# A change to a kernel

A Trainium2 kernel in raw Bass. Each change is traced through the code before it is run; then its result is given, and at the end why.

## The inputs

From the reference program:

~~~python
kernel_name = 'mk_gnn_preln_d4_gnn_r64_4bbb54'
~~~

The reference program's inputs, by name, type and shape:

~~~text
x: float32 [100000, 16]
src: int32 [50000]
dst: int32 [50000]
edge_attr_16: float32 [50000, 16]
edge_type_8: int32 [50000]
edge_type_90: int32 [50000]
edge_weight: float32 [50000]
L0_gnn_W1: float32 [16, 96]
L0_gnn_a_src1: float32 [3, 32]
L0_gnn_a_dst1: float32 [3, 32]
L0_gnn_b1: float32 [96]
L0_gnn_W2: float32 [96, 32]
L0_gnn_a_src2: float32 [1, 32]
L0_gnn_a_dst2: float32 [1, 32]
L0_gnn_b2: float32 [32]
L0_gnn_Wf: float32 [32, 16]
L0_gnn_bf: float32 [16]
L1_gnn_W1: float32 [8, 16, 32]
L1_gnn_root1: float32 [16, 32]
L1_gnn_b1: float32 [32]
L1_gnn_W2: float32 [8, 32, 16]
L1_gnn_root2: float32 [32, 16]
L1_gnn_b2: float32 [16]
L3_gnn_Ws: float32 [16, 16]
L3_gnn_Wa: float32 [1, 48]
L3_gnn_weight: float32 [30, 16, 16]
L3_gnn_w_comp: float32 [90, 30]
~~~

## The kernel

This version passes the check below. Parts that the changes do not touch are left out, as marked.

~~~python
from contextlib import ExitStack
import concourse.bass as bass
from concourse import mybir
ALU = mybir.AluOpType
ACT = mybir.ActivationFunctionType
F32 = mybir.dt.float32
F16 = mybir.dt.float16
I32 = mybir.dt.int32
U32 = mybir.dt.uint32
AX_X = mybir.AxisListType.X
P = 128
FEAT = 16
HEADS1, CH = 3, 32
HID = HEADS1 * CH
NREL, RELS, BASES = 8, 90, 30
C = 800
# ... lines 17 to 32 left out
        self.engine, self.sem, self.n = engine, sem, 0
# ... lines 34 to 37 left out
def hold(engine, sem, value):
    engine.wait_ge(sem, value)
    engine.nop(nofuse=True)
BATCH = 8
def paced(engine, landing, s, first=0):
# ... lines 43 to 53 left out
def gnn_kernel(nc, x, src, dst, edge_attr_16, edge_type_8, edge_type_90, edge_weight,
# ... lines 55 to 91 left out
    with ExitStack() as top:
# ... lines 93 to 98 left out
        before = sb("before", [P, P])
# ... lines 100 to 104 left out
        w1_dense = sb("w1_dense", [P, 8, HID])
# ... lines 106 to 120 left out
        earlier = sb("earlier", [P, 4, P], ctx=sorting)
# ... lines 122 to 131 left out
        with ExitStack() as ctx:
            def tmp(name, shape, dt=F32):
                return sb(name, shape, dt, ctx)
# ... lines 135 to 184 left out
            with nc.Block() as block:
# ... lines 186 to 255 left out
                def _(dve):
# ... lines 257 to 290 left out
                    v.tensor_tensor(w1_dense[:], bcast(w1_rep[:].unsqueeze(1), [P, 8, HID]),
# ... lines 292 to 332 left out
                    for k in range(3):
                        col = 1664 + FEAT * k
                        nc.tensor.matmul(ps[:, col:col + FEAT], wa_wide[:, k], ws_sb[:], start=True, stop=True)
                    nc.tensor.matmul(ps[0:RELS, 2048:2048 + FEAT * FEAT], comp_t[:],
                                     basis[:].rearrange("b i o -> b (i o)"), start=True, stop=True).then_inc(s_prods, 1)
                @block.scalar
                def _(act):
                    MANY = EP // 16 * 16
                    assert EREST % 8 == 0
                    act.wait_ge(s_cleared, 1)
                    for to, frm, landed in ((edge_i[:, 1], dst, s_edges), (edge_i[:, 0], src, s_edges),
                                            (edge_i[:, 2], edge_type_8, s_edges), (edge_i[:, 3], edge_type_90, s_edges),
                                            (weight, edge_weight, s_fields)):
                        by_row = frm[0:EP * T].rearrange("(p t) -> p t", t=T)
                        act.dma_start(to[0:MANY, :], by_row[0:MANY]).then_inc(landed, 16)
                        act.dma_start(to[MANY:EP, :], by_row[MANY:EP]).then_inc(landed, 16)
                        act.dma_start(to[EP:EP + 1, 0:EREST].rearrange("p (a t) -> p a t", a=8),
                                      frm[EP * T:E].rearrange("(p a t) -> p a t", p=1, a=8)).then_inc(landed, 16)
                    by_row = edge_attr_16[0:EP * T].rearrange("(p t) f -> p t f", t=T)
                    act.dma_start(attr[0:MANY], by_row[0:MANY]).then_inc(s_fields, 16)
                    act.dma_start(attr[MANY:EP], by_row[MANY:EP]).then_inc(s_fields, 16)
                    act.dma_start(attr[EP:EP + 1, 0:EREST].rearrange("p (a t) f -> p a (t f)", a=8),
                                  edge_attr_16[EP * T:E].rearrange("(p a t) f -> p a (t f)", p=1, a=8)
                                  ).then_inc(s_fields, 16)
                    act.wait_ge(s_rows_t, 1)
                    nc.scalar.copy(rows[:], ps[0:QT, 0:512].rearrange("q (k p) -> q k p", p=P)).then_inc(s_rows, 1)
                    act.wait_ge(s_rows_t, 2)
                    nc.scalar.copy(rows16[:], ps[0:QT, 512:1024].rearrange("q (k p) -> q k p", p=P)).then_inc(s_rows, 1)
                    act.wait_ge(s_prods, 1)
                    nc.scalar.copy(w_flat[:], ps[0:RELS, 2048:2048 + FEAT * FEAT].rearrange("r (i o) -> r i o", o=FEAT)
                                   ).then_inc(s_flat, 1)
        def ln_front(step, rows_in, t):
            v = nc.vector
            step.link(v.tensor_reduce(t["sum"], rows_in, AX_X, ALU.add))
            step.link(v.scalar_tensor_tensor(t["cent"], bcast(t["sum"].unsqueeze(2), rows_in.shape), -1.0 / FEAT,
                                             rows_in, ALU.mult, ALU.add))
            step.link(v.tensor_tensor(t["sq"], t["cent"], t["cent"], ALU.mult))
            step.link(v.tensor_reduce(t["var"], t["sq"], AX_X, ALU.add))
            return v.tensor_scalar(t["var"], t["var"], 1.0 / FEAT, EPS, ALU.mult, ALU.add)
        def ln_back(step, rows_out, t):
            v = nc.vector
            step.link(v.reciprocal(t["root"], t["root"]))
            return v.scalar_tensor_tensor(rows_out, t["cent"], 0.0, bcast(t["root"].unsqueeze(2), rows_out.shape),
                                          ALU.max, ALU.mult)
        def ln_buffers(ctx, q, tag, sets=1):
            made = []
            cent = sb(f"{tag}_ln_cent", [P, sets, q, FEAT], F32, ctx)
            sq = sb(f"{tag}_ln_sq", [P, q, FEAT], F32, ctx)
            small = sb(f"{tag}_ln_small", [P, sets, 3, q], F32, ctx)
            for b in range(sets):
                made.append({"sum": small[:, b, 0], "var": small[:, b, 1], "root": small[:, b, 2],
                             "cent": cent[:, b], "sq": sq[:]})
            return made
        with ExitStack() as ctx:
            def tmp(name, shape, dt=F32):
                return sb(f"a_{name}", shape, dt, ctx)
            def sem(name):
                return semaphore(ctx, f"a_{name}")
            TB = 7
            NB = T // TB
            Q = 80
            ND = C // Q
            COLS = Q * FEAT
            SUB = 16
            NSUB = C // SUB
            assert T - 2 * NB <= 6 * NSUB
            PER = Q // SUB
            hi = tmp("hi", [P, 2, TB, 2, P], F16)
            lo = tmp("lo", [P, 2, TB, LO], F16)
            cnt = tmp("cnt", [P, C])
            zero = tmp("zero", [P, C])
            start = tmp("start", [P, C])
            base_i = tmp("base_i", [P, 1], I32)
            base_f = tmp("base_f", [P, 1])
            qi = tmp("qi", [P, C], I32)
            qf = tmp("qf", [P, C])
            rem = tmp("rem", [P, C])
            off = tmp("off", [P, C])
            where = tmp("where", [P, C])
            home = tmp("home", [P, C])
# ... lines 413 to 419 stand in the diff
            row2 = tmp("row2", [P, 2, SUB, GAT2])
            t = ln_buffers(ctx, Q, "a", 2)
            ps = psum_all(ctx, "ps_a")
            counts = ps[:, 0:1024].rearrange("p (j z) -> p j z", z=512)[:, :, 0:LO]
            onehot_ok, hist_ok, total_ok, base_ok = sem("onehot_ok"), sem("hist_ok"), sem("total_ok"), sem("base_ok")
            FLIP, SCORE, UP = 1024, 1280, 1536
            ps_o = ps[:, 0:1024].rearrange("p (a z) -> p a z", z=512)[:, :, 0:8 * (CH + 2)].rearrange(
                "p a (n w) -> p a n w", w=CH + 2)
            home_ok, x_clear, step_s = sem("home_ok"), sem("x_clear"), sem("step")
            x_in, out_s = [sem("x_in0"), sem("x_in1")], [sem("out0"), sem("out1")]
            var_ok, root_ok, norm_ok, flip_ok, copy_ok = (sem(n) for n in ("var", "root", "norm", "flip", "copy"))
            score_ok, scored, row_ok, up_ok, exp_ok, act_ok, down_ok, row2_ok = (
                sem(n) for n in ("score", "scored", "row", "up", "exp", "act", "down", "row2"))
            out2_s = [sem("out2_0"), sem("out2_1")]
            gat_in = [sem(f"gat_in{n}") for n in range(T // BATCH)]
            with nc.Block() as block:
                @block.gpsimd
                def _(pool):
                    nc.gpsimd.iota(home[:], pattern=[[1, C]], base=SLOTS, channel_multiplier=ROWS,
                                   allow_small_or_imprecise_dtypes=True).then_inc(home_ok, 1)
                    for s in range(T):
                        part, turn_no = divmod(s - 2 * NB, 6)
                        joins = 4 * part + (0, 1, 1, 2, 3, 3)[turn_no]
                        if part < 0 and s % 2 == 0 and s >= 4:
                            hold(pool, hist_ok, s // 2 - 1)
                        elif joins > 0 and turn_no not in (2, 5):
                            hold(pool, act_ok, joins)
                        pool.indirect_dma_start(pay[:, s, 8:PAY], None, x,
                                                bass.IndirectOffsetOnAxis(gidx[:, s:s + 1], 0)
                                                ).then_inc(gat_in[s // BATCH], 16)
                    all_landed(pool, gat_in, 0, T)
                @block.vector
                def _(dve):
                    v = nc.vector
                    step = Steps(dve, step_s)
                    v.memset(zero[:], 0.0)
                    v.memset(xin[96:P], 0.0).then_inc(x_clear, 1)
                    for k in range(NB):
                        b = k % 2
                        if k >= 2:
                            hold(dve, hist_ok, k - 1)
                        for s in range(TB):
                            e = k * TB + s
                            v.tensor_scalar(hi[:, b, s], iota_hi[:], h_f[:, e:e + 1], None, ALU.is_equal)
                            last = v.tensor_scalar(lo[:, b, s], iota_lo[:], lo_f[:, e:e + 1], None, ALU.is_equal)
                        last.then_inc(onehot_ok, 1)
                    dve.wait_ge(hist_ok, NB)
                    step.link(v.tensor_copy(cnt[:].rearrange("p (j z) -> p j z", z=LO), counts))
                    step.link(v.tensor_tensor_scan(start[:], cnt[:], zero[:], 0.0, ALU.add, ALU.add))
                    v.tensor_copy(base_f[:], start[:, C - 1:C]).then_inc(total_ok, 1)
                    dve.wait_ge(base_ok, 1)
                    step.link(v.tensor_copy(base_i[:], ps[:, 1024:1025]))
                    step.link(v.tensor_copy(base_f[:], base_i[:]))
                    step.link(v.tensor_tensor(start[:], start[:], cnt[:], ALU.subtract))
                    step.link(v.tensor_scalar(start[:], start[:], base_f[:], None, ALU.add))
                    v.tensor_copy(plane[:, 0], start[:])
                    step.link(v.scalar_tensor_tensor(rem[:], start[:], -1.0, cnt[:], ALU.add, ALU.add))
                    step.link(v.tensor_scalar(qi[:], rem[:], 1.0 / T, None, ALU.mult))
                    step.link(v.tensor_copy(qf[:], qi[:]))
                    step.link(v.scalar_tensor_tensor(rem[:], qf[:], -float(T), rem[:], ALU.mult, ALU.add))
                    step.link(v.tensor_scalar(off[:], rem[:], 0.0, None, ALU.is_lt))
                    step.link(v.tensor_tensor(qf[:], qf[:], off[:], ALU.subtract))
                    step.link(v.scalar_tensor_tensor(rem[:], off[:], float(T), rem[:], ALU.mult, ALU.add))
                    step.link(v.tensor_scalar(off[:], rem[:], float(T), None, ALU.is_ge))
                    step.link(v.tensor_tensor(qf[:], qf[:], off[:], ALU.add))
                    step.link(v.scalar_tensor_tensor(rem[:], off[:], -float(T), rem[:], ALU.mult, ALU.add))
                    step.link(v.scalar_tensor_tensor(off[:], qf[:], float(T), start[:], ALU.mult, ALU.is_ge))
                    step.link(v.tensor_scalar(where[:], rem[:], -1.0, float(EXT), ALU.mult, ALU.add))
                    step.link(v.tensor_tensor(where[:], where[:], off[:], ALU.mult))
                    step.link(v.tensor_tensor(where[:], where[:], rem[:], ALU.add))
                    step.link(v.scalar_tensor_tensor(where[:], qf[:], float(ROWS), where[:], ALU.mult, ALU.add))
                    dve.wait_ge(home_ok, 1)
                    step.link(v.tensor_tensor(where[:], where[:], home[:], ALU.subtract))
                    step.link(v.scalar_tensor_tensor(where[:], cnt[:], 0.0, where[:], ALU.is_gt, ALU.mult))
                    step.link(v.tensor_tensor(where[:], where[:], home[:], ALU.add))
                    def front(k):
                        dve.wait_ge(x_in[k % 2], 16 * (k // 2 + 1))
                        ln_front(step, xin[:, k % 2], t[k % 2]).then_inc(var_ok, 1)
                    def back(k):
                        b = k % 2
                        if k >= 2:
                            dve.wait_ge(out_s[b], 16 * (k // 2))
                            dve.wait_ge(flip_ok, PER * (k - 1))
                        hold(dve, root_ok, k + 1)
                        view = norm[:, b].rearrange("p (q f) -> p q f", f=FEAT)
                        ln_back(step, view, t[b]).then_inc(norm_ok, 1)
                        v.tensor_copy(row[:, b, :, GAT1 - 1:GAT1], where[:, k * Q:(k + 1) * Q].unsqueeze(2))
                        hold(dve, norm_ok, k + 1)
                        v.tensor_copy(row[:, b, :, 0:FEAT], view).then_inc(row_ok, 1)
                    const = bcast(w2_const[:].unsqueeze(1).unsqueeze(1), [P, 2, 8, CH + 2])
                    def send(n):
                        b = n % 2
                        hold(dve, down_ok, n + 1)
                        if n >= 2:
                            hold(dve, out2_s[b], 16 * (n // 2))
                        v.tensor_tensor(row2[:, b].rearrange("p (a n) w -> p a n w", n=8), ps_o[:, :, :, 0:GAT2],
                                        const[:, :, :, 0:GAT2], ALU.add).then_inc(row2_ok, 1)
                    front(0)
                    back(0)
                    for n in range(NSUB):
                        k = n // PER
                        for u in range(4):
                            hold(dve, exp_ok, 4 * n + u + 1)
                            v.scalar_tensor_tensor(act_t[:, u], ex[:, u], 1.0, pos[:, u], ALU.min, ALU.add
                                                   ).then_inc(act_ok, 1)
                            if u == 0 and n:
                                send(n - 1)
                        if k + 1 < ND:
                            if n % PER == 1:
                                front(k + 1)
                            if n % PER == 2:
                                back(k + 1)
                    send(NSUB - 1)
                @block.tensor
                def _(pe):
                    mm = nc.tensor.matmul
                    for k in range(NB):
                        hold(pe, onehot_ok, k + 1)
                        for s in range(TB):
                            for j in range(2):
                                last = mm(ps[:, 512 * j:512 * j + LO], hi[:, k % 2, s, j], lo[:, k % 2, s],
                                          start=(k == 0 and s == 0), stop=(k == NB - 1 and s == TB - 1))
                        last.then_inc(hist_ok, 1)
                    hold(pe, total_ok, 1)
                    mm(ps[:, 1024:1025], later[:], base_f[:], start=True, stop=True).then_inc(base_ok, 1)
                    def flip(n):
                        k = n // PER
                        hold(pe, norm_ok, k + 1)
                        if n:
                            hold(pe, copy_ok, n)
                        for g in range(2):
                            c0 = P * (2 * (n % PER) + g)
                            last = nc.tensor.transpose(ps[:, FLIP + P * g:FLIP + P * (g + 1)],
                                                       norm[:, k % 2, c0:c0 + P], ident[:])
                        last.then_inc(flip_ok, 1)
                    def score(n):
# ... lines 556 to 562 stand in the diff
                        if u == 0:
# ... lines 564 to 579 stand in the diff
                            hold(pe, act_ok, 4 * n + u + 1)
                            for m in range(4):
                                node = 8 * (m % 2) + 2 * u + m // 2
                                last = mm(ps_o[:, node // 8, node % 8], act_t[:, u, P * m:P * (m + 1)], w2_ext[:],
                                          start=True, stop=True)
                            if u == 3:
                                last.then_inc(down_ok, 1)
                            if n + 1 < NSUB:
                                up(n + 1, u)
                        if n + 1 < NSUB:
                            score(n + 1)
                @block.scalar
# ... lines 592 to 600 stand in the diff
                        if k >= 2 and n % PER == 0:
                            act.wait_ge(out_s[k % 2], 16 * (k // 2))
                        view = ps[:, SCORE:SCORE + 6 * SUB].rearrange("p (q s) -> p q s", s=6)
                        c0 = SUB * (n % PER)
                        nc.scalar.copy(row[:, k % 2, c0:c0 + SUB, FEAT:FEAT + HEADS1], view[:, :, 0:HEADS1]
                                       ).then_inc(scored, 1)
                    def root(k):
                        hold(act, var_ok, k + 1)
# ... lines 609 to 614 stand in the diff
                            hold(act, up_ok, 4 * n + u + 1)
                            view = ps[0:HID, UP + 512 * u:UP + 512 * (u + 1)]
# ... lines 617 to 625 stand in the diff
                @block.sync
                def _(sp):
                    def load(k):
                        if k >= 2:
                            hold(sp, var_ok, k - 1)
                        sp.dma_start(xin[0:NPART, k % 2], x.rearrange("(p c) f -> p c f", c=C)[:, k * Q:(k + 1) * Q, :]
                                     ).then_inc(x_in[k % 2], 16)
                    sp.wait_ge(x_clear, 1)
                    load(0)
                    load(1)
                    for n in range(NSUB):
                        k = n // PER
                        if n % PER == PER - 1:
                            hold(sp, scored, n + 1)
                            hold(sp, row_ok, k + 1)
                            sp.dma_start(t_gat1.rearrange("(p c) f -> p c f", c=C)[:, k * Q:(k + 1) * Q, :], row[:, k % 2]
                                         ).then_inc(out_s[k % 2], 16)
                            if k + 2 < ND:
                                load(k + 2)
                        hold(sp, row2_ok, n + 1)
                        sp.dma_start(columns_of(t_gat2, SLOTS + SUB * n, SUB), row2[:, n % 2]).then_inc(out2_s[n % 2], 16)
                    for b in range(2):
                        sp.wait_ge(out_s[b], 16 * (ND // 2))
                        sp.wait_ge(out2_s[b], 16 * (NSUB // 2))
        with ExitStack() as ctx:
            def tmp(name, shape, dt=F32):
                return sb(f"c_{name}", shape, dt, ctx)
            def sem(name):
                return semaphore(ctx, f"c_{name}")
            TG = 4
            NGRP = T // TG
            W = TG * P
            hi = tmp("hi", [P, 2, TG, 2, P], F16)
            lo = tmp("lo", [P, 2, TG, LO], F16)
            apart = tmp("apart", [P, 2, W])
            hit = tmp("hit", [P, 2, 2, W])
            rows_d = tmp("rows_d", [P, 4, W])
            rows_h = tmp("rows_h", [P, 2, W], F16)
            junk = tmp("junk", [P, TG, W])
            junk2 = tmp("junk2", [P, TG, LO])
            found = tmp("found", [P, 2, 2, TG])
            pos = tmp("pos", [P, T], I32)
            ps = psum_all(ctx, "ps_c")
            table = ps[:, 0:1024].rearrange("p (j z) -> p j z", z=512)[:, :, 0:LO]
            rows_in = [sem(f"rows_in{n}") for n in range(4)]
            hrow_in = [sem(f"hrow_in{n}") for n in range(2)]
            hit_ok, onehot_ok, dup_ok, apart_ok, plane_ok = (sem(n) for n in ("hit", "onehot", "dup", "apart", "plane"))
            look_ok, used_ok, table_ok, pos_ok, sent = (sem(n) for n in ("look", "used", "table", "pos", "sent"))
            with nc.Block() as block:
                @block.sync
                def _(sp):
                    for g in range(NGRP):
                        if g >= 4:
                            hold(sp, dup_ok, g - 3)
                        sp.dma_start(rows_d[:, g % 4], row_dst[TG * g:TG * (g + 1)].rearrange("s j -> (s j)")
                                     .partition_broadcast(P)).then_inc(rows_in[g % 4], 16)
                        if g >= 2:
                            hold(sp, hit_ok, g - 1)
                        sp.dma_start(rows_h[:, g % 2], row_h[TG * g:TG * (g + 1)].rearrange("s j -> (s j)")
                                     .partition_broadcast(P)).then_inc(hrow_in[g % 2], 16)
                @block.gpsimd
                def _(pool):
                    for g in range(NGRP):
                        hold(pool, pos_ok, g + 1)
                        for s in range(TG):
                            e = TG * g + s
                            pool.indirect_dma_start(t_sort, bass.IndirectOffsetOnAxis(pos[:, e:e + 1], 0),
                                                    pay[:, e, :], None).then_inc(sent, 16)
                    pool.wait_ge(sent, 16 * T)
                @block.scalar
                def _(act):
                    def hits(g):
                        b = g % 2
                        hold(act, hrow_in[b], 16 * (g // 2 + 1))
                        if g:
                            hold(act, hit_ok, g)
                        for j in range(2):
                            last = nc.scalar.activation(apart[:, j], rows_h[:, b], ACT.Square, bias=h_away[:, j:j + 1])
                        last.then_inc(apart_ok, 1)
                        if g >= 2:
# ... lines 706 to 711 left out
                    for g in range(NGRP - 1):
# ... lines 713 to 716 left out
                        nc.scalar.copy(plane[:, (g + 1) % 2].rearrange("p (j z) -> p j z", z=LO), table
# ... lines 718 to 754 left out
                def _(pe):
                    mm = nc.tensor.matmul
                    for j in range(2):
                        mm(ps[:, 512 * j:512 * j + LO], ident[:], plane[:, 0, LO * j:LO * (j + 1)],
                           start=True, stop=True, skip_group_check=True)
                    for g in range(NGRP):
# ... lines 761 to 763 left out
                        if g < NGRP - 1:
                            hold(pe, onehot_ok, g + 1)
                            for s in range(TG):
                                for j in range(2):
                                    last = mm(ps[:, 512 * j:512 * j + LO], hi[:, b, s, j], lo[:, b, s],
# ... lines 769 to 771 left out
                        for s in range(TG):
# ... lines 773 to 776 left out
                            for j in range(2):
                                last = mm(ps[:, bank:bank + LO], hit[:, b, j, P * s:P * (s + 1)],
# ... lines 779 to 808 left out
        with ExitStack() as ctx:
            def tmp(name, shape, dt=F32):
                return sb(f"k_{name}", shape, dt, ctx)
# ... lines 812 to 815 left out
            COLS = Q * FEAT
# ... lines 817 to 826 left out
            norm_t = tmp("norm_t", [P, COLS])
# ... lines 828 to 832 left out
            var_ok, root_ok, norm_ok, flip_ok, copy_ok, prod_ok = (sem(n) for n in (
                "var", "root", "norm", "flip", "copy", "prod"))
            score_ok, x_in = sem("score"), sem("x_in")
            gat_in = [sem(f"gat_in{n}") for n in range(EARLY // BATCH)]
            with nc.Block() as block:
# ... lines 838 to 858 left out
                def _(dve):
# ... lines 860 to 905 left out
                    dve.wait_ge(score_ok, 2 * ND)
# ... lines 907 to 909 left out
                def _(pe):
                    mm = nc.tensor.matmul
# ... lines 912 to 914 left out
                    for k in range(ND):
                        hold(pe, norm_ok, k + 1)
                        if k:
                            hold(pe, copy_ok, k)
# ... lines 919 to 923 left out
                        hold(pe, copy_ok, k + 1)
                        if k:
                            hold(pe, score_ok, 2 * k)
                        for g in range(NG):
                            last = mm(ps[:, 1536 + 48 * g:1584 + 48 * g], norm_t[:, P * g:P * (g + 1)],
# ... lines 929 to 933 left out
                def _(act):
                    act.wait_ge(in_s, 32)
                    nc.scalar.copy(X[:, 0:Q], srt[:, 0:Q, PAY - FEAT:PAY]).then_inc(x_in, 1)
                    nc.scalar.copy(X[:, EXT], srt[:, 0, PAY - FEAT:PAY]).then_inc(x_in, 1)
                    nc.scalar.copy(X[:, Q:T], srt[:, Q:T, PAY - FEAT:PAY]).then_inc(x_in, 1)
                    for k in range(ND):
# ... lines 940 to 944 left out
                        nc.scalar.copy(norm_t[:], ps[:, 0:COLS]).then_inc(copy_ok, 1)
                        hold(act, prod_ok, k + 1)
                        view = ps[:, 1536:1536 + 6 * Q].rearrange("p (q s) -> p q s", s=6)
                        nc.scalar.copy(as1[:, k * Q:(k + 1) * Q], view[:, :, 0:HEADS1]).then_inc(score_ok, 1)
                        nc.scalar.copy(ad1[:, k * Q:(k + 1) * Q], view[:, :, HEADS1:2 * HEADS1]).then_inc(score_ok, 1)
        with ExitStack() as ctx:
            def tmp(name, shape, dt=F32):
                return sb(f"g1_{name}", shape, dt, ctx)
# ... lines 953 to 985 left out
            flip_ok, copy_ok, up_ok, exp_ok, act_ok, down_ok, row_ok = (sem(n) for n in (
                "flip", "copy", "up", "exp", "act", "down", "row"))
# ... lines 988 to 998 left out
            with nc.Block() as block:
# ... lines 1000 to 1016 left out
                def _(pe):
                    mm = nc.tensor.matmul
                    def flip(n):
                        if n:
                            hold(pe, copy_ok, n)
                        hold(pe, mix_ok, n // PER + 1)
                        for g in range(8):
                            q = Q * (n % PER) + 2 * g
                            last = nc.tensor.transpose(ps[0:HID, P * g:P * (g + 1)],
                                                       mix[:, q:q + 2, :].rearrange("p a f -> p (a f)"), ident[:])
                        last.then_inc(flip_ok, 1)
                    flip(0)
                    for n in range(NCH):
                        hold(pe, copy_ok, n + 1)
                        for u in range(4):
# ... lines 1032 to 1035 left out
                            for j in range(2):
                                at = 512 * (u % 2) + 256 * j
                                last = mm(to[:, 256 * j:256 * (j + 1)], w1_half[:, u // 2].rearrange("p h c -> p (h c)"),
                                          mix_t[:, at:at + 256], start=True, stop=True)
                            last.then_inc(up_ok, 1)
                        if (n + 1) % PER and n + 1 < NCH:
                            flip(n + 1)
                        if n:
                            hold(pe, row_ok, n)
                        for u in range(4):
                            hold(pe, act_ok, 4 * n + u + 1)
                            for m in range(4):
                                node = 2 * (4 * (u % 2) + m) + u // 2
                                last = mm(ps_o[:, node // 8, node % 8], act_t[:, u, P * m:P * (m + 1)], w2_ext[:],
# ... lines 1050 to 1057 left out
                        if ("extend", 8) in edge_at.get(n, []):
# ... lines 1059 to 1063 left out
                            for h in range(HEADS1):
                                mm(ps[:, 896 + FEAT * h:896 + FEAT * (h + 1)], reach_t[:, h],
                                   S[:, 8, FEAT * h:FEAT * (h + 1)], start=True, stop=True)
                                last = mm(ps[:, 896 + HF + h:897 + HF + h], reach_t[:, h],
                                          S[:, 8, Z0 + h:Z0 + h + 1], start=True, stop=True)
                            last.then_inc(ext_ok, 1)
                        if (n + 1) % PER == 0 and n + 1 < NCH:
                            flip(n + 1)
                @block.scalar
                def _(act):
                    def copy(n):
                        hold(act, flip_ok, n + 1)
                        nc.scalar.copy(mix_t[:], ps[0:HID, 0:8 * P]).then_inc(copy_ok, 1)
                    def edges(n):
                        for what, i in edge_at.get(n, []):
                            w = widths[i]
                            if what == "extend":
                                hold(act, at_ok, 1)
                                nc.scalar.copy(reach_t[:].rearrange("p h q -> p (h q)"),
# ... lines 1083 to 1095 left out
                    copy(0)
                    for n in range(NCH):
# ... lines 1098 to 1105 left out
                        if n + 1 < NCH:
                            copy(n + 1)
# ... lines 1108 to 1255 left out
        with ExitStack() as ctx:
            def tmp(name, shape, dt=F32):
                return sb(f"g2_{name}", shape, dt, ctx)
# ... lines 1259 to 1292 left out
            mix_ok, elu_ok, ready_ok, flip_ok, copy_ok, prod_ok, var_ok, root_ok, row_ok = (
                sem(n) for n in ("mix", "elu", "ready", "flip", "copy", "prod", "var", "root", "row"))
# ... lines 1295 to 1310 left out
            with nc.Block() as block:
# ... lines 1312 to 1338 left out
                def _(pe):
                    mm = nc.tensor.matmul
                    mm(ps[:, 3584:3585], back[:], ad2[:, EXT, :], start=True, stop=True).then_inc(lead_ok, 1)
                    hold(pe, const_ok, 1)
                    for n in range(NCH):
                        b = n % 2
                        hold(pe, ready_ok, n + 1)
                        if n:
                            hold(pe, copy_ok, n)
# ... lines 1348 to 1352 left out
                        hold(pe, copy_ok, n + 1)
# ... lines 1354 to 1356 left out
                        for lo, hi in ((0, 512), (512, QN * FEAT)):
                            mm(ps[:, base + lo:base + hi], ones_1[:],
                               const_1[:].rearrange("o q f -> o (q f)")[:, lo:hi], start=True, stop=False,
                               skip_group_check=True)
                        for g in range(QN // 4):
                            col = base + 64 * g
                            last = mm(ps[:, col:col + 64], flipped[:, P * g:P * (g + 1)],
# ... lines 1364 to 1366 left out
                        if n == 28:
# ... lines 1368 to 1373 left out
                            mm(ps[:, 3840:3840 + M0], reach_t[:], S[:, widths[-1], 0:M0], start=True, stop=True
                               ).then_inc(ext_ok, 1)
                @block.scalar
                def _(act):
# ... lines 1378 to 1397 left out
                    for n in range(NCH):
# ... lines 1399 to 1401 left out
                        nc.scalar.copy(flipped[:], ps[:, 0:QN * CH]).then_inc(copy_ok, 1)
                        if n == 28:
# ... lines 1404 to 1407 left out
                            nc.scalar.copy(reach_t[:], ps[:, 3712:3712 + P]).then_inc(att_ok, 1)
# ... lines 1409 to 1574 left out
        def relation_pass(tag, table, table_out, F, CW, weights, root, bias, NR, norm, setup):
            EXPAND = NREL * F // P
            ES = 8
# ... lines 1578 to 1587 left out
            with ExitStack() as ctx:
                def tmp(name, shape, dt=F32):
                    return sb(f"{tag}_{name}", shape, dt, ctx)
# ... lines 1591 to 1612 left out
                step_s, expand_ok, lift_ok, drop_ok, turn_ok, y_in, sum_ok, tail_ok, ext_ok = (
                    sem(n) for n in ("step", "expand", "lift", "drop", "turn", "y_in", "sum", "tail", "ext"))
                flip_ok, copy_ok, prod_ok, used_ok, var_ok, root_ok, row_ok, zero_ok, zeroed, key_ok, keys_ok, key_out = (
                    sem(n) for n in ("flip", "copy", "prod", "used", "var", "root", "row", "zero", "zeroed", "key",
                                     "keys", "key_out"))
                ends_ok, carry_ok = sem("ends"), sem("carry")
                with nc.Block() as block:
# ... lines 1620 to 1661 left out
                    def _(pe):
                        mm = nc.tensor.matmul
# ... lines 1664 to 1675 left out
                        def turn(e, q, g):
                            hold(pe, drop_ok, g + 1)
                            for s in range(BS):
                                col = 3584 + 256 * (e % 2) + CW * (BS * q + s)
                                for a in range(EXPAND):
                                    k = s * EXPAND + a
                                    last = mm(ps[:, col:col + CW], msg_t[:, g % 2, P * k:P * (k + 1)], weights(a),
                                              start=(a == 0), stop=(a == EXPAND - 1))
                            last.then_inc(turn_ok, 1)
# ... lines 1685 to 1692 left out
                        for n in range(NCH):
                            hold(pe, hs_in[n % 2], 16 * (n // 2 + 1))
                            if n:
                                hold(pe, copy_ok, n)
# ... lines 1697 to 1702 left out
                            if n == 0:
                                hold(pe, ends_ok, 1)
                                mm(ps[:, 2400:2408], chain[:], ends[:, 0], start=True, stop=True)
                                mm(ps[:, 2408:2416], chain_t[:], ends[:, 1], start=True, stop=True).then_inc(carry_ok, 1)
                            for i, s in sub_at.get(n, []):
# ... lines 1708 to 1712 left out
                                for q in range(NB):
                                    lift(e, q)
                                    if q:
                                        turn(e, q - 1, g0 + q - 1)
                                turn(e, NB - 1, g0 + NB - 1)
                            hold(pe, copy_ok, n + 1)
# ... lines 1719 to 1721 left out
                            for g in range(QN * F // P):
                                last = mm(ps[:, PROD + w * g:PROD + w * (g + 1)], flipped[:, P * g:P * (g + 1)],
# ... lines 1724 to 1726 left out
                        mm(ps[:, 2304:2304 + CW], chain[:], Y[:, (NE - 1) % 2, widths[-1], :],
                           start=True, stop=True).then_inc(ext_ok, 1)
                    @block.scalar
                    def _(act):
                        batch = 0
                        if setup:
                            hold(act, key_ok, 1)
                            nc.scalar.copy(rows[:].rearrange("q k j p -> q (k j p)"), ps[0:T // 4, 0:1024]
                                           ).then_inc(keys_ok, 1)
                        for n in range(NCH):
# ... lines 1737 to 1739 left out
                            nc.scalar.copy(flipped[:], ps[:, 0:QN * F]).then_inc(copy_ok, 1)
# ... lines 1741 to 1743 left out
                            for i, s in sub_at.get(n, []):
                                e = first[i] + s
                                for q in range(NB):
# ... lines 1747 to 1750 left out
                                    nc.scalar.copy(msg_t[:, g % 2], ps[:, 2560 + 512 * (g % 2):3072 + 512 * (g % 2)]
# ... lines 1752 to 1757 left out
                                nc.scalar.copy(Y[:, i % 2, 1 + ES * s:1 + ES * (s + 1), :],
# ... lines 1759 to 1878 left out
        with ExitStack() as ctx:
            def tmp(name, shape, dt=F32):
                return sb(f"r2_{name}", shape, dt, ctx)
# ... lines 1882 to 1884 left out
            ES = 4
# ... lines 1886 to 1908 left out
            flip_ok, copy_ok, prod_ok, used_ok, var_ok, root_ok, row_ok = (
                sem(n) for n in ("flip", "copy", "prod", "used", "var", "root", "row"))
            with nc.Block() as block:
# ... lines 1912 to 1939 left out
                def _(pe):
                    mm = nc.tensor.matmul
# ... lines 1942 to 1950 left out
                    def product(e):
# ... lines 1952 to 1955 left out
                        for j in range(2):
                            last = mm(ps[:, at + 256 * j:at + 256 * (j + 1)], lifted[:, e % 2],
                                      bd_rel2[:, 2 * j:2 * j + 2].rearrange("p s w -> p (s w)"), start=True, stop=True)
                        last.then_inc(product_ok, 1)
                    for n in range(NCH):
                        hold(pe, hs_in[n % 2], 16 * (n // 2 + 1))
                        if n:
                            hold(pe, copy_ok, n)
# ... lines 1964 to 1975 left out
                        hold(pe, copy_ok, n + 1)
                        if n:
                            hold(pe, used_ok, n)
                        for g in range(QN * F // P):
                            last = mm(ps[:, ROOT + 64 * g:ROOT + 64 * (g + 1)], flipped[:, P * g:P * (g + 1)],
# ... lines 1981 to 1983 left out
                    mm(ps[:, EXTRA:EXTRA + CW], chain[:], Y[:, (NE - 1) % 2, widths[-1], :],
                       start=True, stop=True).then_inc(ext_ok, 1)
                @block.scalar
                def _(act):
                    for n in range(NCH):
# ... lines 1989 to 1991 left out
                        nc.scalar.copy(flipped[:], ps[:, 0:QN * F]).then_inc(copy_ok, 1)
                        for i, s in sub_at.get(n, []):
# ... lines 1994 to 1997 left out
                            nc.scalar.copy(lifted[:, e % 2], ps[:, LIFT:LIFT + P]).then_inc(drop_ok, 1)
# ... lines 1999 to 2072 left out
        ES = 8
        NSUB = T // ES
        D_, E_, H_ = 5.0, 0.9, 0.1
        with ExitStack() as ctx:
            def tmp(name, shape, dt=F32):
                return sb(f"l2_{name}", shape, dt, ctx)
# ... lines 2079 to 2106 left out
            with nc.Block() as block:
# ... lines 2108 to 2132 left out
                def _(sp):
# ... lines 2134 to 2140 left out
                    for e in range(NSUB):
# ... lines 2142 to 2150 left out
                def _(pe):
# ... lines 2152 to 2154 left out
                    for e in range(NSUB):
# ... lines 2156 to 2164 left out
                def _(act):
                    for e in range(NSUB):
# ... lines 2167 to 2171 left out
                        nc.scalar.copy(rows[:, e % RR].rearrange("p s f -> p (s f)"), ps[:, 512 * b:512 * b + ES * FEAT]
                                       ).then_inc(rows_ok, 1)
                @block.vector
                def _(dve):
# ... lines 2176 to 2197 left out
                    for e in range(NSUB):
# ... lines 2199 to 2227 left out
            def tmp(name, shape, dt=F32):
                return sb(f"d7_{name}", shape, dt, ctx)
# ... lines 2230 to 2289 left out
        with ExitStack() as ctx:
            def tmp(name, shape, dt=F32):
                return sb(f"l3_{name}", shape, dt, ctx)
# ... lines 2293 to 2316 left out
            with nc.Block() as block:
# ... lines 2318 to 2336 left out
                def _(sp):
                    sp.dma_start(fin[0:NP].rearrange("(p c) f -> p c f", c=C), XD[:]).then_inc(dense_out, 16)
                    for e in range(NSUB):
# ... lines 2340 to 2349 left out
                def _(pe):
                    mm = nc.tensor.matmul
                    mm(ps[:, 2048:2049], back[:], v_dst[:, EXT:EXT + 1], start=True, stop=True).then_inc(lead_ok, 1)
                    for e in range(NSUB):
# ... lines 2354 to 2358 left out
                        for s in range(ES):
                            at = 2048 * (e % 2) + 256 * s
                            last = mm(ps[:, at:at + 256], pick[:, e % 2, s], w_rel[:].rearrange("p i o -> p (i o)"),
# ... lines 2362 to 2364 left out
                    hold(pe, mats_used, NSUB)
                    mm(ps[:, 0:FEAT], chain[:], Y[:, (NE - 1) % 2, widths[-1], :], start=True, stop=True
                       ).then_inc(ext_ok, 1)
                @block.vector
                def _(dve):
# ... lines 2370 to 2389 left out
                    for i in range(NE):
                        b, w = i % 2, widths[i]
                        all_landed(dve, gat_in, QN * i, QN * i + w)
                        for s in range(subs[i]):
                            e = first[i] + s
                            cols = slice(QN * i + ES * s, QN * i + ES * (s + 1))
                            if e + 1 < NSUB:
# ... lines 2397 to 2445 left out
~~~

## The check

Each version is built for the chip and then run in the instruction-level simulator with its race detector on. The run must end, and the outputs must be finite and agree with the reference within bounds. A version can fail by a data race, a semaphore race, a deadlock, NaN or inf, wrong values, a read of memory that it has not written, or a refusal by the build. The simulator fills memory that was never written with NaN and refuses most reads of bytes that still belong to an earlier tile. The race detector takes semaphore waits and drains, with what follows from them, as order. Queue order serves between TensorE's matmuls and transposes, except in the row-tile case below; on another engine it does not order a compute instruction's write after an earlier compute instruction's read, whatever the distance. It also counts as data races, when nothing orders them, two engines on one PSUM bank and 32-partition quadrant, reads included; two matmuls from different row tiles of one tiling mode into one bank and quadrant; and two Pool instructions in which different Q7 cores both read or both write the same 16 partitions, the cores being counted from each operand's start partition. A wait on an engine's compute instruction covers its earlier compute instructions. Most reads of SBUF or PSUM bytes last written under another tensor's name are refused, padding included.

## Change 1, to the kernel above

~~~diff
--- before.py
+++ after.py
@@ -413,7 +413,7 @@
             xin = tmp("xin", [P, 2, Q, FEAT])
             row = tmp("row", [P, 2, Q, GAT1])
             norm = tmp("norm", [P, 2, COLS])
-            norm_t = tmp("norm_t", [P, 2, SUB * FEAT])
+            norm_t = tmp("norm_t", [P, 3, SUB * FEAT])
             pos = tmp("pos", [HID, 4, 512])
             ex = tmp("ex", [HID, 4, 512])
             act_t = tmp("act_t", [HID, 4, 512])
@@ -556,7 +556,7 @@
                         if n:
                             hold(pe, scored, n)
                         for g in range(2):
-                            last = mm(ps[:, SCORE + 48 * g:SCORE + 48 * (g + 1)], norm_t[:, n % 2, P * g:P * (g + 1)],
+                            last = mm(ps[:, SCORE + 48 * g:SCORE + 48 * (g + 1)], norm_t[:, n % 3, P * g:P * (g + 1)],
                                       bd_score[:].rearrange("p j s -> p (j s)"), start=True, stop=True)
                         last.then_inc(score_ok, 1)
                     def up(n, u):
@@ -564,16 +564,17 @@
                             hold(pe, copy_ok, n + 1)
                         to = ps[0:HID, UP + 512 * u:UP + 512 * (u + 1)]
                         for j in range(2):
-                            last = mm(to[:, 256 * j:256 * (j + 1)], w1_dense[:, 2 * u + j], norm_t[:, n % 2],
+                            last = mm(to[:, 256 * j:256 * (j + 1)], w1_dense[:, 2 * u + j], norm_t[:, n % 3],
                                       start=True, stop=True)
                         last.then_inc(up_ok, 1)
                     flip(0)
+                    flip(1)
                     for u in range(4):
                         up(0, u)
                     score(0)
                     for n in range(NSUB):
-                        if n + 1 < NSUB:
-                            flip(n + 1)
+                        if n + 2 < NSUB:
+                            flip(n + 2)
                         if n:
                             hold(pe, row2_ok, n)
                         for u in range(4):
@@ -592,9 +593,9 @@
                 def _(act):
                     def turn(n):
                         hold(act, flip_ok, n + 1)
-                        if n >= 2:
-                            hold(act, score_ok, n - 1)
-                        nc.scalar.copy(norm_t[:, n % 2], ps[:, FLIP:FLIP + SUB * FEAT]).then_inc(copy_ok, 1)
+                        if n >= 3:
+                            hold(act, score_ok, n - 2)
+                        nc.scalar.copy(norm_t[:, n % 3], ps[:, FLIP:FLIP + SUB * FEAT]).then_inc(copy_ok, 1)
                     def take_scores(n):
                         k = n // PER
                         hold(act, score_ok, n + 1)
@@ -609,6 +610,7 @@
                         nc.scalar.activation(t[k % 2]["root"], t[k % 2]["var"], ACT.Sqrt).then_inc(root_ok, 1)
                     root(0)
                     turn(0)
+                    turn(1)
                     for n in range(NSUB):
                         k = n // PER
                         for u in range(4):
@@ -617,9 +619,9 @@
                             nc.scalar.activation(pos[:, u], view, ACT.Relu, bias=b1_col[:, 1:2],
                                                  scale=1.0 / SELU_ALPHA)
                             nc.scalar.activation(ex[:, u], view, ACT.Exp, bias=b1_col[:, 0:1]).then_inc(exp_ok, 1)
-                            if u == 0 and n + 1 < NSUB:
-                                turn(n + 1)
-                            if u == 1:
+                            if u == 1 and n + 2 < NSUB:
+                                turn(n + 2)
+                            if u == 2:
                                 take_scores(n)
                         if n % PER == 1 and k + 1 < ND:
                             root(k + 1)
~~~

### Trace

1. The diff, hunk by hunk.
 - `norm_t` grows from [P, 2, 256] to [P, 3, 256] fp32, which adds 1 KiB per partition.
 - `score(n)` reads `norm_t[:, n % 3]` and writes PSUM columns from SCORE = 1280.
 - `up(n, u)` reads `norm_t[:, n % 3]`. The PE prologue gains `flip(1)`, and the loop issues `flip(n + 2)` instead of `flip(n + 1)`.
 - `turn(n)` writes `norm_t[:, n % 3]`, and its guard becomes `hold(act, score_ok, n - 2)` for n >= 3.
 - The ScalarE prologue gains `turn(1)`.
 - In the ScalarE loop, `turn(n + 2)` runs after u == 1 and `take_scores(n)` after u == 2.

2. Slots of `norm_t`. Does `turn(n)` overwrite a slot still being read?
 - turn(3) writes slot 0, last read by up(0, *) and score(0). It holds score_ok 1, which is score(0).
 - The prologue issues up(0, 0..3) before score(0), and the Trainium skill's TensorE page says matmuls complete in program order, so score_ok 1 covers both readers.
 - turn(27) writes slot 0, used by n = 24, and holds score_ok 25, which is score(24). In iteration 23 all up(24, u) precede score(24).
 - turn(49) writes slot 1, used by n = 46, and holds 47.
 - Readers match: turn(n), up(n) and score(n) all use n % 3, and up(n, 0) holds copy_ok n + 1. Every slot is written under this name before it is read, and the index never exceeds 2. These accesses are ordered.

3. Space. The growth is 256 × 4 = 1024 bytes per partition. The total cannot be formed because allocations are left out. The operands stay fp32 in SBUF with the same inner shape, so legality does not change.

4. Availability of `norm`. Does the earlier flip ask for a chunk that VectorE makes only later?
 - PER = 80 / 16 = 5, NSUB = 50, ND = 10.
 - flip(5) is now issued at PE iteration 3 and holds norm_ok 2. VectorE runs `back(1)` after its iteration 2, and ScalarE runs `root(1)` after its iteration 1. Both need only work from iterations up to 2.
 - flip(10) is issued at iteration 8, and `back(2)` runs after VectorE iteration 7. back(2) holds flip_ok 5, that is flip(0) to flip(4), issued by PE iteration 2.
 - flip(45) is issued at iteration 43, and `back(9)` runs after iteration 42 with flip_ok 40, met by flip(39) at iteration 37.
 - The overwritten half of `norm` was last used by chunk k - 2, whose five flips that wait covers. No cycle arises here.

5. Flip and turn counts.
 - flip(1) holds copy_ok 1, from turn(0). flip(2) at iteration 0 holds copy_ok 2, from the prologue turn(1), which holds flip_ok 2, from flip(1).
 - At iteration n, flip(n + 2) holds copy_ok n + 2, from turn(n + 1), placed in ScalarE iteration n - 1. flip(49) at iteration 47 holds 49, from turn(48) in iteration 46.
 - `score(n + 1)` holds scored n + 1, from take_scores(n) in ScalarE iteration n, which needs score(n) from the previous PE iteration.
 - The waits advance without a loop. The FLIP columns themselves are never overwritten before their copy.

6. Banks. FLIP covers columns 1024 to 1279, and 1024 / 512 = 2. SCORE covers 1280 to 1375, and floor(1280 / 512) is also 2. `turn` therefore reads the bank that `score` writes, on all 128 partitions. The Trainium skill's PSUM page says two engines in one bank and quadrant collide even at disjoint columns. Each turn must be ordered against each score, not only against flips.

7. Steady state in bank 2. Does score(n + 1) meet turn(n + 2)?
 - For n = 1, PE issues flip(3) and later holds act_ok 8 before the last down products and score(2).
 - act_ok 8 follows exp_ok 8. The ScalarE instruction for exp_ok 8 (u = 3) stands after turn(3) (u = 1), and a wait on it covers the earlier copy. The pair is ordered.
 - Does take_scores(1) meet flip(3)? It stands after turn(3), which held flip_ok 4, so flip(3) is finished. The next bank 2 writer is score(2), which holds scored 2.
 - Does flip(3) meet take_scores(0)? The preceding score(1) held scored 1, so it does not.
 - At n = 48 and 49 there is no flip, and score(49) holds scored 49. The end is ordered too.

8. The prologue in bank 2. Does score(0) meet turn(1)?
 - PE order is flip(0), flip(1), up(0, 0..3), score(0). ScalarE order is root(0), turn(0), turn(1), then the loop.
 - turn(1) becomes ready at flip_ok 2. It has no score_ok hold because n < 3. It reads FLIP in bank 2 and raises copy_ok to 2.
 - After flip(1), PE meets only up(0, 0)'s `hold(pe, copy_ok, n + 1)` with n = 0, that is copy_ok 1. turn(0) already gave that, and flip(1) had held the same value.
 - score(0) skips `if n: hold(pe, scored, n)` and writes columns 1280 to 1375 in bank 2.
 - The first PE wait on turn(1) is copy_ok 2 in flip(2), after score(0). act_ok also comes only after it.
 - No path leads from the end of turn(1)'s read to score(0), and none leads from score(0) to turn(1). The eight up matmuls give only time, not order.

9. In the version before the change, the prologue had only turn(0) before score(0), and up(0, 0) held copy_ok 1 for it. The added pair flip(1) / turn(1) is what leaves a ScalarE read open there.

10. Weighing. Slots, counts and steady-state banks close. The prologue leaves turn(1)'s ScalarE read of bank 2 unordered with score(0)'s TensorE write of bank 2, in all quadrants. A detector that works from waits finds it whatever the timing, early in this phase and before any output could be compared. The forecast is a data race of the PSUM bank kind.

Verdict before the run: it fails with a data race (chance of passing: 4 in 100).

### Result

The version failed with a data race.

~~~text
PsumBankConflict: PSUM bank conflict (core 0): Activation READ(ps_a) and the earlier PE WRITE(ps_a) both use PSUM bank 2, partitions 0-31, and nothing orders them: the earlier instruction is PE instruction #813 and engine Activation is only synchronized with PE instructions through #803.
Prior Instruction I-4930 :  PE Matmult out=[dt.float32@ps_a_set+1328:[[4096, 128], [1, 48]]] in=[dt.float32@bd_score_set:[[48, 128], [1, 48]], dt.float32@a_norm_t_set+128:[[768, 128], [1, 128]]] start_tensor_calc=True stop_tensor_calc=True tile_size=(128, 128) tile_position=(0, 0)  update:S[a_score]++1
Current Instruction I-7213 : ACT TensorCopy out=[dt.float32@a_norm_t_set+256:[[768, 128], [1, 256]]] in=[dt.float32@ps_a_set+1024:[[4096, 128], [1, 256]]]  update:S[a_copy]++1
  F
~~~

## Trying a fix

Step 8 found it: PE #813 is `score(0)`'s second matmul, writing column 1328; the Activation copy from column 1024 is `turn(1)`, filling slot 1 at offset 256. Activation knows PE only through #803. A repair must finish `turn(1)` before `score(0)`: a wait for `copy_ok` 2.

~~~diff
--- before.py
+++ after.py
@@ -572,4 +572,5 @@
                     for u in range(4):
                         up(0, u)
+                    hold(pe, copy_ok, 2)
                     score(0)
                     for n in range(NSUB):
~~~

The second `copy_ok` increment comes from `turn(1)`, which needs only `flip_ok` 2 from `flip(1)`, already issued, so the wait cannot deadlock. `score(0)` then follows the bank 2 read. Later scores follow their turns through `act_ok`, and `take_scores` stays behind `flip(n + 2)` through `turn(n + 2)`. No count or space changes. `copy_ok` 3 needs `flip(2)`, behind the new wait. The remaining risk is a fault in left-out code. Chance of passing: 94 in 100.

The patched version passed the check.

The patch cures the fault: the passing run confirms that `turn(1)`'s read now precedes `score(0)`, with three slots and early flips kept; the patched version was not run on a chip. It gives up only the overlap of those two in the prologue. "A repair must finish `turn(1)` before `score(0)`" is too strict: `turn(1)` could instead hold `score_ok` 1, the opposite order.

## Why change 1 failed

The deciding rule, in the check's text and the Trainium skill's PSUM page, is that two engines in one bank and quadrant need an order, even on disjoint columns. In the passing kernel `flip(1)` came after `score(0)`, so flip_ok 2 covered that write.

On a chip the pair is a real hazard: if they coincide, the PSUM page gives an error and mostly wrong read data. Whether the timing coincides was not run.

The trace in hindsight. The forecast of a data race was right, with the same cause. Step 8 decided it, on top of step 6. Recounted, the slots for n = 3, 27 and 49, the `norm` waits flip_ok 5 and 40, and the 1024 bytes of growth hold. The passing run settles, for the patched version, the doubts on slot reuse, on deadlock in the deeper pipeline and on space. It also bears out step 7, since turns and scores still share bank 2 there and the check reports no conflict. The verdict rests on printed lines.

To carry over. When a pipeline stage is issued earlier, recheck every other region in the same PSUM bank, above all in the prologue, where the loop's waits, here `act_ok`, do not yet stand and guards such as `if n:` skip others. An old order may have come only from the later issue position.
